# A change to a kernel

A Trainium2 kernel in raw Bass. Each change is traced through the code before it is run; then its result is given, and at the end why.

## The inputs

From the reference program:

~~~python
kernel_name = 'mk_prb_d1_jaxref_r8_3d02a6'
~~~

The reference program's inputs, by name, type and shape:

~~~text
L0_attn_x: float32 [2, 2048, 128]
L0_attn_W_in: float32 [128, 512]
L0_attn_b_in: float32 [512]
L0_attn_W_x: float32 [256, 32]
L0_attn_b_x: float32 [32]
L0_attn_W_dt: float32 [256, 256]
L0_attn_b_dt: float32 [256]
L0_attn_W_out: float32 [256, 128]
L0_attn_b_out: float32 [128]
L0_attn_A_log: float32 [256, 16]
L0_attn_D_param: float32 [256]
L0_ffn_router_w: float32 [128, 8]
L0_ffn_router_b: float32 [8]
L0_ffn_routed_w1: float32 [8, 128, 64]
L0_ffn_routed_w3: float32 [8, 128, 64]
L0_ffn_routed_w2: float32 [8, 64, 128]
L0_ffn_shared_w1: float32 [2, 128, 64]
L0_ffn_shared_w3: float32 [2, 128, 64]
L0_ffn_shared_w2: float32 [2, 64, 128]
~~~

## The kernel

This version passes the check below. Parts that the changes do not touch are left out, as marked.

~~~python
import concourse.bass as bass
from concourse import mybir
from contextlib import ExitStack
F32 = mybir.dt.float32
BF16 = mybir.dt.bfloat16
U32 = mybir.dt.uint32
ALU = mybir.AluOpType
ACT = mybir.ActivationFunctionType
EXP_LN_SET = "natural_log_exp_and_others"
P = 128
BATCH, SEQ, D = 2, 2048, 128
INNER, STATES = 256, 16
KD = INNER // P
EXPERTS, SHARED, H = 8, 2, 64
EPT = P // H
RT = EXPERTS // EPT
ET = (EXPERTS + SHARED) // EPT
CHUNK = 512
NT = CHUNK // P
CHUNKS = BATCH * SEQ // CHUNK
CPB = SEQ // CHUNK
PARTS = 3
BC = 2 * STATES
SPREAD = PARTS * (BC + EXPERTS)
EPS = 1e-5
BIG = 3.4028234e38
POOL_B = [s for s in range(STATES) if s % 2 == 1]
DVE_B = [s for s in range(STATES) if s not in POOL_B]
POOL_B_LAST = [5, 11]
C_RING, Y_RING, B_RING, BX_DVE_RING, BX_POOL_RING, H_RING = 4, 4, 4, 4, 4, 8
assert len(POOL_B) % BX_POOL_RING == 0 and len(DVE_B) % BX_DVE_RING == 0
N_FIRST, N_WEIGHTS, N_SMALL = 5, 11, 4 + PARTS
ACT_STEPS, DVE_STEPS = 2 * 4, 2 * 2
SLOT = {"T0": 6, "R0": 7, "Z0": 8, "Z1": 8, "Z2": 9, "Z3": 9, "O0": 10, "A0": 10, "X0": 11, "D0": 12, "O1": 12,
        "D1": 13, "A1": 13, "O2": 14, "O3": 14, "A2": 15, "A3": 16, "A4": 17, "M0": 19, "M1": 19,
        "G0": 20, "M2": 20, "G1": 21, "G2": 21, "M3": 21, "G3": 22, "M4": 22}
JOBS = list(SLOT)
JOB_BANKS = 3
while len(JOBS) % JOB_BANKS:
    JOBS.append("--")
BANK = {job: i % JOB_BANKS for i, job in enumerate(JOBS)}
LOAD_B, SPREAD_B, BX, DECAY, SCAN, LOAD_C, TIMES_C, SUM = 1, 0, -1, -3, -4, -4, -6, -8
STATS, RSTD, NORM, FINISH_Y, TOP2, DIFF, RATIO, TOTAL, GATES, SILU_XZ = 2, 2, 4, 7, 8, 8, 9, 10, 10, 10
SAVE_BC, REST_1, PART_2, REST_2, DTU, SILU_UP, RESIDUAL = 13, 13, 14, 15, 15, 19, 8
LOAD_X, LOAD_RESIDUAL, SEND = 6, 0, 15
class Chunk:
    def __init__(self, k, turn=None):
        self.k, self.turn, self.parity = k, turn, k % 2
    def __add__(self, d):
        return Chunk(self.k + d, self.turn)
    def count(self, per, more):
        v = per * self.k + more
        return v if self.turn is None else self.turn * (2 * per) + v
    @property
    def index(self):
        return self.count(1, 0)
    def since(self, k):
        return self.turn is not None or self.k >= k
    @property
    def pool_b(self):
        return POOL_B_LAST if self.turn is None and self.k == CHUNKS - 1 else POOL_B
    @property
    def dve_b(self):
        return [s for s in range(STATES) if s not in self.pool_b]
    @property
    def first(self):
        return self.turn is None and self.k == 0
    @property
    def real(self):
        return self.turn is not None or 0 <= self.k < CHUNKS
class Steps:
    def __init__(self):
        self.n, self.turn, self.per = 0, None, 0
    def next(self):
        self.n += 1
        return self.n if self.turn is None else self.turn * self.per + self.n
    def enter(self, turn, per):
        self.turn, self.per, self.base = turn, per, self.n
    def leave(self, turns):
        assert self.n - self.base == self.per, (self.n - self.base, self.per)
        self.n, self.turn = self.base + turns * self.per, None
def job_before(n, job):
    i = JOBS.index(job) - JOB_BANKS
    while True:
        m = n if i >= 0 else n + -1
        before = JOBS[i % len(JOBS)]
        if before == "--" or not job_lives(m, before):
            i -= JOB_BANKS
            if m.turn is None and m.k < 0:
                return None
            if i < -len(JOBS):
                return None
            continue
        return m, before
def job_lives(n, job):
    return n.turn is not None or (0 <= n.k - 2 < CHUNKS if job[0] == "O" else n.real)
def at_state(c, slot, ahead):
    return c + (slot + ahead) // STATES, (slot + ahead) % STATES
def mixed_layer_program(nc, x, W_in, b_in, W_x, b_x, W_dt, b_dt, W_out, b_out, A_log, D_param,
                        router_w, router_b, routed_w1, routed_w3, routed_w2,
# ... lines 101 to 104 left out
    with ctx:
        def sb(name, shape, dt=F32):
            return ctx.enter_context(nc.sbuf_tensor(name, shape, dt))
        def pb(name, shape):
            return ctx.enter_context(nc.psum_tensor(name, shape, F32))
        def sem(name):
            return ctx.enter_context(nc.semaphore(name))
        w_in = sb("w_in", [P, 2 * INNER])
        w_x3 = sb("w_x3", [P, KD, PARTS * BC])
# ... lines 114 to 116 left out
        w1 = sb("w1", [P, EXPERTS + SHARED, H])
# ... lines 118 to 121 left out
        bias_dt = sb("bias_dt", [P, KD])
# ... lines 123 to 125 left out
        a_log = sb("a_log", [P, KD, STATES])
        a_neg = sb("a_neg", [P, KD, STATES])
        ident = sb("ident", [P, P])
        selector = sb("selector", [SPREAD, STATES + RT, P], BF16)
# ... lines 130 to 157 left out
        xz = sb("xz", [P, 2, 2 * KD, CHUNK])
# ... lines 159 to 165 left out
        dtu = sb("dtu", [P, 2, KD, CHUNK])
# ... lines 167 to 169 left out
        h_ring = sb("h_ring", [P, KD, H_RING, CHUNK])
        bx_dve = sb("bx_dve", [P, BX_DVE_RING, KD, CHUNK])
        bx_pool = sb("bx_pool", [P, BX_POOL_RING, KD, CHUNK])
        b_sb = sb("b_sb", [P, B_RING, CHUNK])
# ... lines 174 to 176 left out
        decay_ps = pb("decay_ps", [P, KD, CHUNK])
        b_ps = pb("b_ps", [P, CHUNK])
# ... lines 179 to 181 left out
        s_weights = sem("weights_loaded")
        s_small = sem("small_loaded")
        s_selector = sem("selector_made")
# ... lines 185 to 211 left out
        s_silu = sem("silu_done")
# ... lines 213 to 218 left out
        s_parts = sem("parts_ready")
# ... lines 220 to 222 left out
        s_dt = sem("dt_ready")
        s_dtu = sem("dtu_ready")
# ... lines 225 to 227 left out
        s_Bps = sem("b_spread")
        s_Gps = sem("gate_spread")
        s_saved = sem("bc_saved")
        s_Bsb = [sem(f"b_loaded_{i}") for i in range(B_RING)]
# ... lines 232 to 247 left out
        block = ctx.enter_context(nc.Block())
        def whole_run(eng, main, steps=None, per=0, first=1, last=CHUNKS - 2):
            chunks = [Chunk(k) for k in range(-1, CHUNKS + 1)]
            pairs = (last - first + 1) // 2
# ... lines 252 to 263 left out
        def _(sp):
            def load_x(c):
                if c.since(2):
                    sp.wait_ge(s_xn, c.count(1, -1))
                sp.dma_start(x_t[:, c.parity], x_v[c.index]).then_inc(s_x[c.parity], 16)
            def load_residual(c):
                if c.since(1):
                    sp.wait_ge(s_sent, c.count(16, 0))
                sp.dma_start(x_res[:], x_v[c.index]).then_inc(s_res, 16)
            def send(c):
                sp.wait_ge(s_out, c.count(NT, NT))
                sp.dma_start(out_v[c.index], out_sb[:]).then_inc(s_sent, 16)
            def save_bc(n):
                sp.wait_ge(s_xdbl, n.count(1, 1))
                sp.dma_start(bc_rows[n.parity], rest[0:BC, :]).then_inc(s_saved, 16)
            def load_b(c, s):
                k = c.pool_b.index(s)
                if k == 0 and c.turn is None:
                    sp.wait_ge(s_saved, c.count(16, 16))
                if k >= B_RING or c.since(1):
                    sp.wait_ge(s_bxp, c.count(len(POOL_B), k + 1 - B_RING))
                sp.dma_start(b_sb[:, k % B_RING], bc_rows[c.parity, s:s + 1, :].to_broadcast([P, CHUNK])
                             ).then_inc(s_Bsb[k % B_RING], 16)
            def load_c(c, s):
                if s >= C_RING or c.since(1):
                    sp.wait_ge(s_hc, c.count(STATES, s + 1 - C_RING))
                sp.dma_start(c_sb[:, s % C_RING],
                             bc_rows[c.parity, STATES + s:STATES + s + 1, :].to_broadcast([P, CHUNK])
                             ).then_inc(s_Csb[s % C_RING], 16)
            def main(c):
                n = c + 1
                for slot in range(STATES):
                    if slot == SEND and (c + -1).real:
                        send(c + -1)
                    d, s = at_state(c, slot, LOAD_B)
                    if d.real and s in d.pool_b:
                        load_b(d, s)
                    d, s = at_state(c, slot, LOAD_C)
                    if d.real:
                        load_c(d, s)
                    if slot == SAVE_BC and n.real:
                        save_bc(n)
                    if slot == LOAD_X and (n + 1).real and (n + 1).since(2):
                        load_x(n + 1)
                    if slot == LOAD_RESIDUAL and (c + -1).real:
                        load_residual(c + -1)
            load_x(Chunk(0))
            sp.dma_start(ident[:], ident_c).then_inc(s_ident, 16)
            for dst, src in [
                (w_r[:], router_w), (w_in[:], W_in), (iota[:], iota_c),
                (w1[:, 0:EXPERTS, :], routed_w1.rearrange("e d h -> d e h")),
                (w1[:, EXPERTS:, :], shared_w1.rearrange("e d h -> d e h")),
            ]:
                sp.dma_start(dst, src).then_inc(s_first, 16)
            for dst, src in [
                (rows[:], rows_c), (part_mask[:], part_mask_c),
                (w_dt[:], W_dt.rearrange("(k p) n -> p k n", p=P)),
                (w3[:, 0:EXPERTS, :], routed_w3.rearrange("e d h -> d e h")),
                (w3[:, EXPERTS:, :], shared_w3.rearrange("e d h -> d e h")),
                (keep[:], keep_c), (d_par[:], D_param),
                (bias_out[:], b_out.rearrange("(a d) -> a d", a=1).to_broadcast([P, D])),
                (w_out[:], W_out.rearrange("(k p) n -> p k n", p=P)),
                (w2[:, 0:RT, :], routed_w2.rearrange("(j e) h d -> (e h) j d", e=EPT)),
                (w2[:, RT, :], shared_w2.rearrange("e h d -> (e h) d")),
            ]:
                sp.dma_start(dst, src).then_inc(s_weights, 16)
            load_x(Chunk(1))
            whole_run(sp, main, first=2, last=CHUNKS - 3)
            sp.wait_ge(s_sent, 16 * CHUNKS)
            sp.wait_ge(s_saved, 16 * CHUNKS)
        @block.gpsimd
        def _(pool):
            def inverse_deviation(n):
                pool.wait_ge(s_stats, n.count(1, 1))
                pool.tensor_tensor(minus_mean[:], mean_var[:, :, 0], minus_one[:], ALU.mult)
                pool.tensor_tensor(var_eps[:], mean_var[:, :, 1], eps[:], ALU.add).then_inc(s_vareps, 1)
                pool.wait_ge(s_vareps, n.count(1, 1))
                pool.tensor_tensor(rstd[:], var_eps[:], minus_half[:], ALU.pow).then_inc(s_rstd, 1)
                pool.wait_ge(s_rstd, n.count(1, 1))
                pool.tensor_tensor(shift[:], minus_mean[:], rstd[:], ALU.mult).then_inc(s_shift, 1)
            def wide(ap):
                return ap.unsqueeze(3).to_broadcast([P, NT, 2, EXPERTS])
            def second_less_first(n):
                pool.wait_ge(s_top, n.count(1, 1))
                pool.tensor_tensor(diff[:], top[:, :, 1], top[:, :, 0], ALU.subtract).then_inc(s_diff, 1)
                pool.tensor_copy(top_f[:], top_at[:, :, 0:2]).then_inc(s_diff, 1)
            def gates(n):
                pool.wait_ge(s_gate1, n.count(1, 1))
                pool.tensor_tensor(gate[:, :, 1], ratio[:], gate[:, :, 0], ALU.mult).then_inc(s_gate2, 1)
                pool.wait_ge(s_gate2, n.count(1, 1))
                pool.tensor_tensor(pick[:], pick[:], wide(gate[:]), ALU.mult).then_inc(s_pick, 1)
                pool.wait_ge(s_pick, n.count(1, 1))
                for q in range(PARTS):
                    ins = pool.tensor_tensor(gates3[:, :, q], pick[:, :, 0], pick[:, :, 1], ALU.add)
                ins.then_inc(s_gates, 1)
            def make_selectors():
                pool.wait_ge(s_weights, 16 * N_WEIGHTS)
                pool.tensor_copy(selector[:, 0:STATES], rows[:, 0:STATES].unsqueeze(2).to_broadcast([SPREAD, STATES, P])
                                 ).then_inc(s_selector, 1)
                pool.tensor_copy(selector[:, STATES:].rearrange("r j (e h) -> r (j e) h", e=EPT),
                                 rows[:, STATES:].unsqueeze(2).to_broadcast([SPREAD, EXPERTS, H])).then_inc(s_selector, 1)
            def dt_times_u(n):
                pool.wait_ge(s_dt, n.count(KD, KD))
                pool.tensor_tensor(dtu[:, n.parity], dt[:, n.parity], xz[:, n.parity, 0:KD],
                                   ALU.mult).then_inc(s_dtu, 1)
            def residual_plus_bias(c):
                pool.wait_ge(s_res, c.count(16, 16))
                pool.tensor_tensor(x_res[:], x_res[:], bias_out[:].unsqueeze(1).to_broadcast([P, NT, D]),
                                   ALU.add).then_inc(s_resid, 1)
            def bx(c, s):
                k = c.pool_b.index(s)
                if k == 0:
                    pool.wait_ge(s_dtu, c.count(1, 1))
                loads = len(POOL_B) // B_RING
                pool.wait_ge(s_Bsb[k % B_RING], c.count(16 * loads, 16 * (k // B_RING + 1)))
                before = (c.pool_b if k >= BX_POOL_RING else POOL_B)[k - BX_POOL_RING]
                if k >= BX_POOL_RING:
                    pool.wait_ge(s_scan, c.count(KD * STATES, KD * (before + 1)))
                elif c.since(1):
                    pool.wait_ge(s_scan, c.count(KD * STATES, KD * (before + 1 - STATES)))
                pool.tensor_tensor(bx_pool[:, k % BX_POOL_RING], dtu[:, c.parity],
                                   b_sb[:, k % B_RING].unsqueeze(1).to_broadcast([P, KD, CHUNK]),
                                   ALU.mult).then_inc(s_bxp, 1)
            def h_times_c(c, s):
                loads = STATES // C_RING
                pool.wait_ge(s_Csb[s % C_RING], c.count(16 * loads, 16 * (s // C_RING + 1)))
                pool.wait_ge(s_scan, c.count(KD * STATES, KD * (s + 1)))
                if s >= Y_RING or c.since(1):
                    pool.wait_ge(s_sum, c.count(STATES, s + 1 - Y_RING))
                pool.tensor_tensor(hc[:, s % Y_RING], h_ring[:, :, s % H_RING],
                                   c_sb[:, s % C_RING].unsqueeze(1).to_broadcast([P, KD, CHUNK]),
                                   ALU.mult).then_inc(s_hc, 1)
            def main(c):
                for slot in range(STATES):
                    n = c + 1
                    d, s = at_state(c, slot, BX)
                    if d.real and s in d.pool_b:
                        bx(d, s)
                    if slot == RSTD and n.real:
                        inverse_deviation(n)
                        if n.first:
                            make_selectors()
                    if slot == DIFF and n.real:
                        second_less_first(n)
                    if slot == GATES and n.real:
                        gates(n)
                    if slot == DTU and n.real:
                        dt_times_u(n)
                    d, s = at_state(c, slot, TIMES_C)
                    if d.real:
                        h_times_c(d, s)
                    if slot == RESIDUAL and (c + -1).real:
                        residual_plus_bias(c + -1)
            for q in range(PARTS):
                pool.dma_start(bias_x3[q * BC:(q + 1) * BC, :], b_x.rearrange("(n a) -> n a", a=1)
                               ).then_inc(s_biasx, 16)
            pool.memset(minus_half[:], -0.5).then_inc(s_half, 1)
# ... lines 421 to 425 left out
        def _(act):
            steps = Steps()
            def normalise(n):
                act.wait_ge(s_shift, n.count(1, 1))
                for t in range(NT):
                    ins = nc.scalar.activation(xn[:, t], x_t[:, n.parity, t], ACT.Identity,
                                               scale=rstd[:, t:t + 1], bias=shift[:, t:t + 1])
                ins.then_inc(s_xn, 1)
            def transposed_rows(n):
                act.wait_ge(s_T, n.count(1, 1))
                nc.scalar.copy(xn_t[:], job_ps[BANK["T0"]][:]).then_inc(s_xnT, 1)
            def decay_rates():
                act.wait_ge(s_small, 16 * N_SMALL)
                nc.scalar.activation(a_neg[:], a_log[:], ACT.Exp).then_inc(s_a, 1)
                act.wait_ge(s_a, 1)
                nc.scalar.activation(a_neg[:], a_neg[:], ACT.Copy, scale=-1.0).then_inc(s_a, 1)
            def input_projection(n, m):
                if m == 0 and n.since(2):
                    act.wait_ge(s_yz, n.count(1, -1))
                if m == 0 and n.first:
                    decay_rates()
                act.wait_ge(s_Z, n.count(2 * KD, m + 1))
                nc.scalar.activation(xz[:, n.parity, m], job_ps[BANK[f"Z{m}"]][:], ACT.Identity,
                                     bias=bias_in[:, m:m + 1]).then_inc(s_xz, 1)
            def expert_up(n, j):
                act.wait_ge(s_A, n.count(ET, j + 1))
                nc.scalar.copy(up[:, j], job_ps[BANK[f"A{j}"]][:]).then_inc(s_up, 1)
            def first_part(n):
                if n.first:
                    act.wait_ge(s_biasx, 16 * PARTS)
                    act.wait_ge(s_nobias, 1)
                act.wait_ge(s_X, n.count(1, 1))
                nc.scalar.activation(rest[:], job_ps[BANK["X0"]][0:SPREAD, :], ACT.Identity,
                                     bias=bias_x3[:, 0:1]).then_inc(s_xdbl, 1)
                act.wait_ge(s_xdbl, n.count(1, 1))
                nc.scalar.copy(part[:], rest[:]).then_inc(s_p1, 1)
            def second_part(n):
                act.wait_ge(s_r1, n.count(1, 1))
                nc.scalar.copy(part[:], rest[:]).then_inc(s_p2, 1)
            def softplus_begin(n, k):
                ps = job_ps[BANK[f"D{k}"]]
                act.wait_ge(s_D, n.count(KD, k + 1))
                nc.scalar.activation(soft[:, k], ps[:], ACT.Abs, bias=bias_dt[:, k:k + 1]).then_inc(s_act, 1)
                nc.scalar.activation(dt[:, n.parity, k], ps[:], ACT.Relu, bias=bias_dt[:, k:k + 1]).then_inc(s_relu, 1)
            def softplus_end(n, k):
                act.wait_ge(s_act, steps.next())
                nc.scalar.activation(soft[:, k], soft[:, k], ACT.Exp, scale=-1.0).then_inc(s_act, 1)
                act.wait_ge(s_act, steps.next())
                nc.scalar.activation(soft[:, k], soft[:, k], ACT.Ln, bias=1.0).then_inc(s_soft, 1)
            def silu_xz(n):
                act.wait_ge(s_xz, n.count(2 * KD, 2 * KD))
                nc.scalar.activation(xz[:, n.parity], xz[:, n.parity], ACT.Silu).then_inc(s_silu, 1)
                nc.scalar.preload_act_table_set(EXP_LN_SET)
            def silu_up(n):
                act.wait_ge(s_up, n.count(ET, ET))
                nc.scalar.activation(up[:], up[:], ACT.Silu).then_inc(s_upsilu, 1)
                nc.scalar.preload_act_table_set(EXP_LN_SET)
            def gate_ratio(n):
                act.wait_ge(s_diff, n.count(2, 2))
                nc.scalar.activation(ratio[:], diff[:], ACT.Exp).then_inc(s_ratio, 1)
                act.wait_ge(s_ratio, n.count(1, 1))
                nc.scalar.activation(total[:], ratio[:], ACT.Identity, bias=1.0).then_inc(s_total, 1)
            def decay(c, s):
                if s == 0 and c.first:
                    act.wait_ge(s_a, 2)
                for k in range(KD):
                    if s == 0:
                        act.wait_ge(s_dt, c.count(KD, k + 1))
                    if s > 0 or c.since(1):
                        act.wait_ge(s_scan, c.count(KD * STATES, KD * (s - 1) + k + 1))
                    nc.scalar.activation(decay_ps[:, k], dt[:, c.parity, k], ACT.Exp,
                                         scale=a_neg[:, k, s:s + 1]).then_inc(s_decay, 1)
            def evacuate(n, slot):
                for job in JOBS:
                    k = int(job[1]) if job in SLOT else None
                    if SLOT.get(job) != slot - 1:
                        continue
                    if job[0] == "T":
                        transposed_rows(n)
                    if job[0] == "Z":
                        input_projection(n, k)
                    if job[0] == "A":
                        expert_up(n, k)
                    if job[0] == "X":
                        first_part(n)
                    if job[0] == "D":
                        softplus_begin(n, k)
                        softplus_end(n, k)
            def main(c):
                n = c + 1
                for slot in range(STATES):
                    d, s = at_state(c, slot, DECAY)
                    if d.real:
                        decay(d, s)
                    if c.real:
                        evacuate(c, slot + STATES)
                        if slot + STATES == SILU_UP:
                            silu_up(c)
                    if n.real:
                        evacuate(n, slot)
                        if slot == NORM:
                            normalise(n)
                        if slot == RATIO:
                            gate_ratio(n)
                        if slot == PART_2:
                            second_part(n)
                        if slot == SILU_XZ:
                            silu_xz(n)
            small = [
                (bias_in[:], b_in),
                (bias_r[:], router_b.rearrange("(a d) -> a d", a=1).to_broadcast([P, EXPERTS])),
            ]
            small += [(w_x3[:, :, q * BC:(q + 1) * BC], W_x.rearrange("(k p) n -> p k n", p=P)) for q in range(PARTS)]
            small += [(bias_dt[:], b_dt), (a_log[:], A_log.rearrange("(k p) s -> p k s", p=P))]
            assert len(small) == N_SMALL
            for dst, src in small:
                act.dma_start(dst, src).then_inc(s_small, 16)
            nc.scalar.preload_act_table_set(EXP_LN_SET)
            whole_run(act, main, steps, ACT_STEPS)
        @block.vector
        def _(dve):
            V = nc.vector
            steps = Steps()
            def every_tile(ap):
                return ap.unsqueeze(1).to_broadcast([P, NT, EXPERTS])
            def norm_stats(n):
                loaded = 16 * (n.k // 2 + 1)
                dve.wait_ge(s_x[n.parity], loaded if n.turn is None else n.turn * 16 + loaded)
                for t in range(NT):
                    ins = V.bn_stats(stats[:, t], x_t[:, n.parity, t])
                ins.then_inc(s_dve, 1)
                dve.wait_ge(s_dve, steps.next())
                V.memset(seat[:], 0.0)
                for t in range(NT):
                    ins = V.bn_aggr(mean_var[:, t], stats[:, t])
                ins.then_inc(s_stats, 1)
            def route_top(n):
                if n.first:
                    dve.wait_ge(s_small, 16 * N_SMALL)
                    dve.wait_ge(s_first, 16 * N_FIRST)
                dve.wait_ge(s_R, n.count(1, 1))
                V.tensor_tensor(logits[:], job_ps[BANK["R0"]][:, 0:NT * EXPERTS].rearrange("p (t e) -> p t e", t=NT),
# ... lines 568 to 578 left out
            def first_gate(n):
                dve.wait_ge(s_total, n.count(1, 1))
                V.tensor_tensor(pick[:], iota[:].unsqueeze(1).unsqueeze(1).to_broadcast([P, NT, 2, EXPERTS]),
                                top_f[:].unsqueeze(3).to_broadcast([P, NT, 2, EXPERTS]), ALU.is_equal)
                V.reciprocal(gate[:, :, 0], total[:]).then_inc(s_gate1, 1)
            def take_part_1(n):
                if n.first:
                    dve.wait_ge(s_weights, 16 * N_WEIGHTS)
                dve.wait_ge(s_saved, n.count(16, 16))
                dve.wait_ge(s_p1, n.count(1, 1))
                V.scalar_tensor_tensor(rest[:], part[:], part_mask[:, 0:1], rest[:], ALU.mult, ALU.add).then_inc(s_r1, 1)
            def take_part_2(n):
                dve.wait_ge(s_p2, n.count(1, 1))
                V.scalar_tensor_tensor(parts[:, n.parity], part[:], part_mask[:, 1:2], rest[:],
                                       ALU.mult, ALU.add).then_inc(s_parts, 1)
            def softplus_sum(n, k):
                dve.wait_ge(s_soft, n.count(KD, k + 1))
                V.tensor_tensor(dt[:, n.parity, k], dt[:, n.parity, k], soft[:, k], ALU.add).then_inc(s_dt, 1)
            def hidden(n, j):
                if j == 0:
                    dve.wait_ge(s_upsilu, n.count(1, 1))
                dve.wait_ge(s_M, n.count(ET, j + 1))
                V.tensor_tensor(hid[:, n.parity, j], job_ps[BANK[f"M{j}"]][:], up[:, j], ALU.mult).then_inc(s_hid, 1)
            def gated(n, j):
                dve.wait_ge(s_Gps, n.count(RT, j + 1))
                dve.wait_ge(s_hid, n.count(ET, j + 1))
                V.tensor_tensor(hid[:, n.parity, j], job_ps[BANK[f"G{j}"]][:], hid[:, n.parity, j],
                                ALU.mult).then_inc(s_gated, 1)
            def bx(c, s):
                k = c.dve_b.index(s)
                if k == 0:
                    dve.wait_ge(s_dtu, c.count(1, 1))
                dve.wait_ge(s_Bps, c.count(len(DVE_B), k + 1))
                before = (c.dve_b if k >= BX_DVE_RING else DVE_B)[k - BX_DVE_RING]
                if k >= BX_DVE_RING:
                    dve.wait_ge(s_scan, c.count(KD * STATES, KD * (before + 1)))
                elif c.since(1):
                    dve.wait_ge(s_scan, c.count(KD * STATES, KD * (before + 1 - STATES)))
                V.tensor_tensor(bx_dve[:, k % BX_DVE_RING], b_ps[:].unsqueeze(1).to_broadcast([P, KD, CHUNK]),
                                dtu[:, c.parity], ALU.mult).then_inc(s_bxd, 1)
            def scan(c, s):
                if s in c.pool_b:
                    k, src, ring = c.pool_b.index(s), bx_pool, BX_POOL_RING
                    dve.wait_ge(s_bxp, c.count(len(POOL_B), k + 1))
                else:
                    k, src, ring = c.dve_b.index(s), bx_dve, BX_DVE_RING
                    dve.wait_ge(s_bxd, c.count(len(DVE_B), k + 1))
                if s % H_RING == 0:
                    extra = 0 if c.turn is None and c.k == CHUNKS - 1 else s // H_RING
                    dve.wait_ge(s_carry, c.count(STATES // H_RING, 1 + extra))
                if s >= H_RING or c.since(1):
                    dve.wait_ge(s_hc, c.count(STATES, s + 1 - H_RING))
                for d in range(KD):
                    dve.wait_ge(s_decay, c.count(KD * STATES, KD * s + d + 1))
                    V.tensor_tensor_scan(h_ring[:, d, s % H_RING], decay_ps[:, d], src[:, k % ring, d],
                                         carry[:, d, s:s + 1], ALU.mult, ALU.add).then_inc(s_scan, 1)
            def keep_carry(c, s):
                dve.wait_ge(s_scan, c.count(KD * STATES, KD * (s + 1)))
                following = (c + 1).index
                V.tensor_scalar(carry[:, :, s + 1 - H_RING:s + 1], h_ring[:, :, :, CHUNK - 1],
                                keep[:, 0, bass.ds(following, 1)], keep[:, 1, bass.ds(following, 1)],
                                ALU.max, ALU.min).then_inc(s_carry, 1)
            def finish_y(c):
                dve.wait_ge(s_sum, c.count(STATES, STATES))
                for k in range(KD):
                    V.scalar_tensor_tensor(y_ps[:, k], xz[:, c.parity, k], d_par[:, k:k + 1], y_ps[:, k],
                                           ALU.mult, ALU.add).then_inc(s_skip, 1)
                dve.wait_ge(s_skip, c.count(KD, KD))
                V.tensor_tensor(yz[:], y_ps[:], xz[:, c.parity, KD:], ALU.mult).then_inc(s_yz, 1)
            def add_residual(c, t):
                dve.wait_ge(s_O, c.count(NT, t + 1))
                if t == 0:
                    dve.wait_ge(s_resid, c.count(1, 1))
                V.tensor_tensor(out_sb[:, t], job_ps[BANK[f"O{t}"]][:, 0:D], x_res[:, t], ALU.add).then_inc(s_out, 1)
# ... lines 653 to 671 left out
            def main(c):
                n = c + 1
                for slot in range(STATES):
# ... lines 675 to 688 left out
                    for t in range(NT):
                        if slot == SLOT[f"O{t}"] + 1 and (c + -1).real:
                            add_residual(c + -1, t)
            V.memset(bias_x3[PARTS * BC:SPREAD, :], 0.0).then_inc(s_nobias, 1)
            V.memset(carry[:], 0.0).then_inc(s_carry, 1)
            whole_run(dve, main, steps, DVE_STEPS)
        @block.tensor
        def _(pe):
            mm = nc.tensor.matmul
            def bank_for(n, job):
                found = job_before(n, job)
                if found:
                    m, before = found
                    kind, j = before[0], int(before[1])
                    if kind == "T":
                        pe.wait_ge(s_xnT, m.count(1, 1))
                    elif kind == "R":
                        pe.wait_ge(s_logits, m.count(1, 1))
                    elif kind == "Z":
                        pe.wait_ge(s_xz, m.count(2 * KD, j + 1))
                    elif kind == "A":
                        pe.wait_ge(s_up, m.count(ET, j + 1))
                    elif kind == "O":
                        pe.wait_ge(s_out, m.count(NT, j + 1 - 2 * NT))
                    elif kind == "X":
                        pe.wait_ge(s_xdbl, m.count(1, 1))
                    elif kind == "D":
                        pe.wait_ge(s_relu, m.count(KD, j + 1))
                    elif kind == "M":
                        pe.wait_ge(s_hid, m.count(ET, j + 1))
                    elif kind == "G":
                        pe.wait_ge(s_gated, m.count(RT, j + 1))
                return job_ps[BANK[job]]
            def project_out(c, t, ps):
                if t == 0:
                    pe.wait_ge(s_gated, c.count(RT, RT))
                    pe.wait_ge(s_hid, c.count(ET, ET))
                    pe.wait_ge(s_yz, c.count(1, 1))
                tile = slice(t * P, (t + 1) * P)
                for j in range(ET):
                    mm(ps[:, 0:D], hid[:, c.parity, j, tile], w2[:, j], start=(j == 0), stop=False)
                for k in range(KD):
                    ins = mm(ps[:, 0:D], yz[:, k, tile], w_out[:, k], start=False, stop=(k == KD - 1))
                ins.then_inc(s_O, 1)
            def front_job(n, job):
                ps = bank_for(n, job)
                u = xz[:, n.parity]
                kind, j = job[0], int(job[1])
                if kind == "T" and n.first:
                    pe.wait_ge(s_ident, 16)
                if kind == "R" and n.first:
                    pe.wait_ge(s_first, 16 * N_FIRST)
                if kind == "X" and n.first:
                    pe.wait_ge(s_small, 16 * N_SMALL)
                if kind == "D" and n.first:
                    pe.wait_ge(s_weights, 16 * N_WEIGHTS)
                if kind == "G" and n.first:
                    pe.wait_ge(s_selector, 2)
                if kind == "T":
                    pe.wait_ge(s_xn, n.count(1, 1))
                    for t in range(NT):
                        ins = nc.tensor.transpose(ps[:, t * P:(t + 1) * P], xn[:, t], ident[:])
                    ins.then_inc(s_T, 1)
                if kind == "R":
                    pe.wait_ge(s_xnT, n.count(1, 1))
                    for t in range(NT):
                        ins = mm(ps[:, t * EXPERTS:(t + 1) * EXPERTS], xn_t[:, t * P:(t + 1) * P], w_r[:],
                                 start=True, stop=True)
                    ins.then_inc(s_R, 1)
                if kind == "Z":
                    mm(ps[:], w_in[:, j * P:(j + 1) * P], xn_t[:], start=True, stop=True).then_inc(s_Z, 1)
                if kind == "A":
                    mm(ps[:], w1[:, EPT * j:EPT * (j + 1)], xn_t[:], start=True, stop=True).then_inc(s_A, 1)
                if kind == "O":
                    project_out(n + -2, j, ps)
                if kind == "X":
                    pe.wait_ge(s_silu, n.count(1, 1))
                    pe.wait_ge(s_gates, n.count(1, 1))
                    for k in range(KD):
                        mm(ps[0:PARTS * BC, :], w_x3[:, k], u[:, k], start=(k == 0), stop=(k == KD - 1))
                    for t in range(NT):
                        ins = mm(ps[PARTS * BC:SPREAD, t * P:(t + 1) * P],
                                 gates3[:, t].rearrange("p q e -> p (q e)"), ident[:], start=True, stop=True)
                    ins.then_inc(s_X, 1)
                if kind == "D":
                    for k in range(KD):
                        ins = mm(ps[:], w_dt[:, k, j * P:(j + 1) * P], u[:, k], start=(k == 0), stop=(k == KD - 1))
                    ins.then_inc(s_D, 1)
                if kind == "M":
                    mm(ps[:], w3[:, EPT * j:EPT * (j + 1)], xn_t[:], start=True, stop=True).then_inc(s_M, 1)
                if kind == "G":
                    pe.wait_ge(s_parts, n.count(1, 1))
                    mm(ps[:], selector[:, STATES + j], parts[:, n.parity], start=True, stop=True).then_inc(s_Gps, 1)
            def spread_b(c, s):
                k = c.dve_b.index(s)
                if k == 0:
                    pe.wait_ge(s_parts, c.count(1, 1))
                if k > 0 or c.since(1):
                    pe.wait_ge(s_bxd, c.count(len(DVE_B), k))
                mm(b_ps[:], selector[:, s], parts[:, c.parity], start=True, stop=True).then_inc(s_Bps, 1)
            def sum_states(c, s):
                pe.wait_ge(s_hc, c.count(STATES, s + 1))
                if s == 0 and c.since(1):
                    pe.wait_ge(s_yz, c.count(1, 0))
                for d in range(KD):
                    ins = mm(y_ps[:, d], ident[:], hc[:, s % Y_RING, d], start=(s == 0), stop=(s == STATES - 1))
                ins.then_inc(s_sum, 1)
            def jobs(n, slot):
                for job in JOBS:
                    if SLOT.get(job) == slot and job_lives(n, job):
                        front_job(n, job)
            def main(c):
                for slot in range(STATES):
                    d, s = at_state(c, slot, SUM)
                    if d.real and s > 0:
                        sum_states(d, s)
                    e, i = at_state(c, slot, SPREAD_B)
                    if e.real and i in e.dve_b:
                        spread_b(e, i)
                    jobs(c, slot + STATES)
                    jobs(c + 1, slot)
                    if d.real and s == 0:
                        sum_states(d, s)
            whole_run(pe, main, first=2, last=CHUNKS - 3)
_INS = ["L0_attn_x", "L0_attn_W_in", "L0_attn_b_in", "L0_attn_W_x", "L0_attn_b_x", "L0_attn_W_dt", "L0_attn_b_dt",
# ... lines 814 to 816 left out
def _constants(np):
# ... lines 818 to 831 left out
    iota = np.tile(np.arange(EXPERTS, dtype=np.float32), (P, 1))
    return [("ident", np.eye(P, dtype=np.float32)), ("rows", rows), ("part_mask", mask), ("iota", iota),
            ("keep", keep)]
def kernel(**inputs):
# ... lines 836 to 843 left out
    for name, a in list(data.items()) + _constants(_np):
        a = _np.ascontiguousarray(a)
        arrays[f"in_{name}_dram"] = a
        args.append(nc.dram_tensor(f"in_{name}_dram", a.shape, mybir.dt.from_np(a.dtype), kind="ExternalInput").ap())
    args.append(nc.dram_tensor("bc_rows", (2, BC, CHUNK), F32, kind="Internal").ap())
    args.append(nc.dram_tensor("out_dram", (BATCH, SEQ, D), F32, kind="ExternalOutput").ap())
# ... lines 850 to 853 left out
~~~

## The check

Each version is built for the chip and then run in the instruction-level simulator with its race detector on. The run must end, and the outputs must be finite and agree with the reference within bounds. A version can fail by a data race, a semaphore race, a deadlock, NaN or inf, wrong values, a read of memory that it has not written, or a refusal by the build. The simulator fills memory that was never written with NaN and refuses most reads of bytes that still belong to an earlier tile.

## Change 1, to the kernel above

~~~diff
--- before.py
+++ after.py
@@ -24,12 +24,13 @@
 SPREAD = PARTS * (BC + EXPERTS)
 EPS = 1e-5
 BIG = 3.4028234e38
-POOL_B = [s for s in range(STATES) if s % 2 == 1]
+POOL_B = [1, 3, 5, 7, 10, 12, 14]
 DVE_B = [s for s in range(STATES) if s not in POOL_B]
 POOL_B_LAST = [5, 11]
-C_RING, Y_RING, B_RING, BX_DVE_RING, BX_POOL_RING, H_RING = 4, 4, 4, 4, 4, 8
-assert len(POOL_B) % BX_POOL_RING == 0 and len(DVE_B) % BX_DVE_RING == 0
-N_FIRST, N_WEIGHTS, N_SMALL = 5, 11, 4 + PARTS
+C_RING, Y_RING, B_RING, BX_DVE_RING, BX_POOL_RING, H_RING = 4, 4, 2, 3, 2, 8
+assert 2 * len(POOL_B) % BX_POOL_RING == 0 and 2 * len(DVE_B) % BX_DVE_RING == 0
+assert 2 * len(POOL_B) % B_RING == 0
+N_FIRST, N_WEIGHTS, N_SMALL = 3, 13 + PARTS, 4
 ACT_STEPS, DVE_STEPS = 2 * 4, 2 * 2
 SLOT = {"T0": 6, "R0": 7, "Z0": 8, "Z1": 8, "Z2": 9, "Z3": 9, "O0": 10, "A0": 10, "X0": 11, "D0": 12, "O1": 12,
         "D1": 13, "A1": 13, "O2": 14, "O3": 14, "A2": 15, "A3": 16, "A4": 17, "M0": 19, "M1": 19,
@@ -41,7 +42,7 @@
 BANK = {job: i % JOB_BANKS for i, job in enumerate(JOBS)}
 LOAD_B, SPREAD_B, BX, DECAY, SCAN, LOAD_C, TIMES_C, SUM = 1, 0, -1, -3, -4, -4, -6, -8
 STATS, RSTD, NORM, FINISH_Y, TOP2, DIFF, RATIO, TOTAL, GATES, SILU_XZ = 2, 2, 4, 7, 8, 8, 9, 10, 10, 10
-SAVE_BC, REST_1, PART_2, REST_2, DTU, SILU_UP, RESIDUAL = 13, 13, 14, 15, 15, 19, 8
+SAVE_BC, REST_1, PART_2, REST_2, DTU, SILU_UP, RESIDUAL = 13, 13, 14, 15, (14, 15), 19, 8
 LOAD_X, LOAD_RESIDUAL, SEND = 6, 0, 15
 class Chunk:
     def __init__(self, k, turn=None):
@@ -68,6 +69,11 @@
     @property
     def real(self):
         return self.turn is not None or 0 <= self.k < CHUNKS
+def ring_slot(c, per, k, ring):
+    return (per * c.k + k) % ring
+def ring_fills(c, per, k, ring):
+    fills = (per * c.k + k) // ring + 1
+    return fills if c.turn is None else c.turn * (2 * per // ring) + fills
 class Steps:
     def __init__(self):
         self.n, self.turn, self.per = 0, None, 0
@@ -282,8 +288,9 @@
                     sp.wait_ge(s_saved, c.count(16, 16))
                 if k >= B_RING or c.since(1):
                     sp.wait_ge(s_bxp, c.count(len(POOL_B), k + 1 - B_RING))
-                sp.dma_start(b_sb[:, k % B_RING], bc_rows[c.parity, s:s + 1, :].to_broadcast([P, CHUNK])
-                             ).then_inc(s_Bsb[k % B_RING], 16)
+                i = ring_slot(c, len(POOL_B), k, B_RING)
+                sp.dma_start(b_sb[:, i], bc_rows[c.parity, s:s + 1, :].to_broadcast([P, CHUNK])
+                             ).then_inc(s_Bsb[i], 16)
             def load_c(c, s):
                 if s >= C_RING or c.since(1):
                     sp.wait_ge(s_hc, c.count(STATES, s + 1 - C_RING))
@@ -311,11 +318,12 @@
             sp.dma_start(ident[:], ident_c).then_inc(s_ident, 16)
             for dst, src in [
                 (w_r[:], router_w), (w_in[:], W_in), (iota[:], iota_c),
-                (w1[:, 0:EXPERTS, :], routed_w1.rearrange("e d h -> d e h")),
-                (w1[:, EXPERTS:, :], shared_w1.rearrange("e d h -> d e h")),
             ]:
                 sp.dma_start(dst, src).then_inc(s_first, 16)
             for dst, src in [
+                (w1[:, 0:EXPERTS, :], routed_w1.rearrange("e d h -> d e h")),
+                (w1[:, EXPERTS:, :], shared_w1.rearrange("e d h -> d e h")),
+                *[(w_x3[:, :, q * BC:(q + 1) * BC], W_x.rearrange("(k p) n -> p k n", p=P)) for q in range(PARTS)],
                 (rows[:], rows_c), (part_mask[:], part_mask_c),
                 (w_dt[:], W_dt.rearrange("(k p) n -> p k n", p=P)),
                 (w3[:, 0:EXPERTS, :], routed_w3.rearrange("e d h -> d e h")),
@@ -362,9 +370,9 @@
                                  ).then_inc(s_selector, 1)
                 pool.tensor_copy(selector[:, STATES:].rearrange("r j (e h) -> r (j e) h", e=EPT),
                                  rows[:, STATES:].unsqueeze(2).to_broadcast([SPREAD, EXPERTS, H])).then_inc(s_selector, 1)
-            def dt_times_u(n):
-                pool.wait_ge(s_dt, n.count(KD, KD))
-                pool.tensor_tensor(dtu[:, n.parity], dt[:, n.parity], xz[:, n.parity, 0:KD],
+            def dt_times_u(n, k):
+                pool.wait_ge(s_dt, n.count(KD, k + 1))
+                pool.tensor_tensor(dtu[:, n.parity, k], dt[:, n.parity, k], xz[:, n.parity, k],
                                    ALU.mult).then_inc(s_dtu, 1)
             def residual_plus_bias(c):
                 pool.wait_ge(s_res, c.count(16, 16))
@@ -373,16 +381,16 @@
             def bx(c, s):
                 k = c.pool_b.index(s)
                 if k == 0:
-                    pool.wait_ge(s_dtu, c.count(1, 1))
-                loads = len(POOL_B) // B_RING
-                pool.wait_ge(s_Bsb[k % B_RING], c.count(16 * loads, 16 * (k // B_RING + 1)))
+                    pool.wait_ge(s_dtu, c.count(KD, KD))
+                i, loads = ring_slot(c, len(POOL_B), k, B_RING), ring_fills(c, len(POOL_B), k, B_RING)
+                pool.wait_ge(s_Bsb[i], loads * 16)
                 before = (c.pool_b if k >= BX_POOL_RING else POOL_B)[k - BX_POOL_RING]
                 if k >= BX_POOL_RING:
                     pool.wait_ge(s_scan, c.count(KD * STATES, KD * (before + 1)))
                 elif c.since(1):
                     pool.wait_ge(s_scan, c.count(KD * STATES, KD * (before + 1 - STATES)))
-                pool.tensor_tensor(bx_pool[:, k % BX_POOL_RING], dtu[:, c.parity],
-                                   b_sb[:, k % B_RING].unsqueeze(1).to_broadcast([P, KD, CHUNK]),
+                pool.tensor_tensor(bx_pool[:, ring_slot(c, len(POOL_B), k, BX_POOL_RING)], dtu[:, c.parity],
+                                   b_sb[:, i].unsqueeze(1).to_broadcast([P, KD, CHUNK]),
                                    ALU.mult).then_inc(s_bxp, 1)
             def h_times_c(c, s):
                 loads = STATES // C_RING
@@ -401,14 +409,14 @@
                         bx(d, s)
                     if slot == RSTD and n.real:
                         inverse_deviation(n)
-                        if n.first:
-                            make_selectors()
                     if slot == DIFF and n.real:
                         second_less_first(n)
                     if slot == GATES and n.real:
                         gates(n)
-                    if slot == DTU and n.real:
-                        dt_times_u(n)
+                        if n.first:
+                            make_selectors()
+                    if slot in DTU and n.real:
+                        dt_times_u(n, DTU.index(slot))
                     d, s = at_state(c, slot, TIMES_C)
                     if d.real:
                         h_times_c(d, s)
@@ -474,7 +482,9 @@
                 nc.scalar.activation(soft[:, k], soft[:, k], ACT.Ln, bias=1.0).then_inc(s_soft, 1)
             def silu_xz(n):
                 act.wait_ge(s_xz, n.count(2 * KD, 2 * KD))
-                nc.scalar.activation(xz[:, n.parity], xz[:, n.parity], ACT.Silu).then_inc(s_silu, 1)
+                u, z = xz[:, n.parity, 0:KD], xz[:, n.parity, KD:]
+                nc.scalar.activation(u, u, ACT.Silu).then_inc(s_silu, 1)
+                nc.scalar.activation(z, z, ACT.Silu).then_inc(s_silu, 1)
                 nc.scalar.preload_act_table_set(EXP_LN_SET)
             def silu_up(n):
                 act.wait_ge(s_up, n.count(ET, ET))
@@ -521,22 +531,21 @@
                         evacuate(c, slot + STATES)
                         if slot + STATES == SILU_UP:
                             silu_up(c)
+                    if n.real and slot == PART_2:
+                        second_part(n)
                     if n.real:
                         evacuate(n, slot)
                         if slot == NORM:
                             normalise(n)
                         if slot == RATIO:
                             gate_ratio(n)
-                        if slot == PART_2:
-                            second_part(n)
                         if slot == SILU_XZ:
                             silu_xz(n)
             small = [
                 (bias_in[:], b_in),
                 (bias_r[:], router_b.rearrange("(a d) -> a d", a=1).to_broadcast([P, EXPERTS])),
+                (bias_dt[:], b_dt), (a_log[:], A_log.rearrange("(k p) s -> p k s", p=P)),
             ]
-            small += [(w_x3[:, :, q * BC:(q + 1) * BC], W_x.rearrange("(k p) n -> p k n", p=P)) for q in range(PARTS)]
-            small += [(bias_dt[:], b_dt), (a_log[:], A_log.rearrange("(k p) s -> p k s", p=P))]
             assert len(small) == N_SMALL
             for dst, src in small:
                 act.dma_start(dst, src).then_inc(s_small, 16)
@@ -607,21 +616,23 @@
             def bx(c, s):
                 k = c.dve_b.index(s)
                 if k == 0:
-                    dve.wait_ge(s_dtu, c.count(1, 1))
+                    dve.wait_ge(s_dtu, c.count(KD, KD))
                 dve.wait_ge(s_Bps, c.count(len(DVE_B), k + 1))
                 before = (c.dve_b if k >= BX_DVE_RING else DVE_B)[k - BX_DVE_RING]
                 if k >= BX_DVE_RING:
                     dve.wait_ge(s_scan, c.count(KD * STATES, KD * (before + 1)))
                 elif c.since(1):
                     dve.wait_ge(s_scan, c.count(KD * STATES, KD * (before + 1 - STATES)))
-                V.tensor_tensor(bx_dve[:, k % BX_DVE_RING], b_ps[:].unsqueeze(1).to_broadcast([P, KD, CHUNK]),
+                V.tensor_tensor(bx_dve[:, ring_slot(c, len(DVE_B), k, BX_DVE_RING)], b_ps[:].unsqueeze(1).to_broadcast([P, KD, CHUNK]),
                                 dtu[:, c.parity], ALU.mult).then_inc(s_bxd, 1)
             def scan(c, s):
                 if s in c.pool_b:
-                    k, src, ring = c.pool_b.index(s), bx_pool, BX_POOL_RING
+                    k = c.pool_b.index(s)
+                    bx_s = bx_pool[:, ring_slot(c, len(POOL_B), k, BX_POOL_RING)]
                     dve.wait_ge(s_bxp, c.count(len(POOL_B), k + 1))
                 else:
-                    k, src, ring = c.dve_b.index(s), bx_dve, BX_DVE_RING
+                    k = c.dve_b.index(s)
+                    bx_s = bx_dve[:, ring_slot(c, len(DVE_B), k, BX_DVE_RING)]
                     dve.wait_ge(s_bxd, c.count(len(DVE_B), k + 1))
                 if s % H_RING == 0:
                     extra = 0 if c.turn is None and c.k == CHUNKS - 1 else s // H_RING
@@ -630,7 +641,7 @@
                     dve.wait_ge(s_hc, c.count(STATES, s + 1 - H_RING))
                 for d in range(KD):
                     dve.wait_ge(s_decay, c.count(KD * STATES, KD * s + d + 1))
-                    V.tensor_tensor_scan(h_ring[:, d, s % H_RING], decay_ps[:, d], src[:, k % ring, d],
+                    V.tensor_tensor_scan(h_ring[:, d, s % H_RING], decay_ps[:, d], bx_s[:, d],
                                          carry[:, d, s:s + 1], ALU.mult, ALU.add).then_inc(s_scan, 1)
             def keep_carry(c, s):
                 dve.wait_ge(s_scan, c.count(KD * STATES, KD * (s + 1)))
@@ -738,9 +749,7 @@
                     pe.wait_ge(s_ident, 16)
                 if kind == "R" and n.first:
                     pe.wait_ge(s_first, 16 * N_FIRST)
-                if kind == "X" and n.first:
-                    pe.wait_ge(s_small, 16 * N_SMALL)
-                if kind == "D" and n.first:
+                if kind == "A" and j == 0 and n.first:
                     pe.wait_ge(s_weights, 16 * N_WEIGHTS)
                 if kind == "G" and n.first:
                     pe.wait_ge(s_selector, 2)
@@ -762,7 +771,7 @@
                 if kind == "O":
                     project_out(n + -2, j, ps)
                 if kind == "X":
-                    pe.wait_ge(s_silu, n.count(1, 1))
+                    pe.wait_ge(s_silu, n.count(2, 1))
                     pe.wait_ge(s_gates, n.count(1, 1))
                     for k in range(KD):
                         mm(ps[0:PARTS * BC, :], w_x3[:, k], u[:, k], start=(k == 0), stop=(k == KD - 1))
~~~

### Trace

1. The diff, hunk by hunk.
 - Constants: `POOL_B` gets 7 states, so `DVE_B` has 9. B_RING=2, BX_DVE_RING=3, BX_POOL_RING=2. N_FIRST=3, N_WEIGHTS=16, N_SMALL=4. `DTU` becomes (14, 15).
 - `ring_slot` and `ring_fills` are new. `load_b`, Pool `bx`, DVE `bx` and `scan` use them on b_sb, s_Bsb, bx_pool and bx_dve.
 - SP loads: w1 and w_x3 move to s_weights. ACT keeps 4 small loads.
 - `dt_times_u` is split per k, so s_dtu counts KD per chunk.
 - `make_selectors` moves from slot RSTD=2 to slot GATES=10, after `gates(n)`.
 - `silu_xz` splits into u and z. X waits for s_silu at 2n+1.
 - `second_part` moves ahead of `evacuate(n, slot)`.
 - PE: the s_small wait before X and the s_weights wait before D go. A0 waits for s_weights.

2. Do the load counts match? s_first covers w_r, w_in and iota: 3. s_weights covers 2 w1, 3 w_x3 and the 11 old ones: 16, so 256 is reached only when all have landed. s_small covers bias_in, bias_r, bias_dt and a_log: 4. The old value `4 + PARTS` was 7 and matched its list too.

3. Do the readers still wait? PE reads w_in in Z (slot 8), after R0's `s_first` wait. It reads w1 first in A0 (slot 10), behind the new wait. w_x3 is read in X0 (slot 11) and w_dt in D0 (slot 12), both later on the same queue. ACT reads bias_in after `decay_rates()`, which waits for 64, and bias_dt after that. Closed.

4. Ring places of Pool. The writer of global fill g=7c+k uses slot g%2. Chunk 0: slots 0,1,0,1,0,1,0. Chunk 1 starts at g=7, slot 1. One loop turn is 14 fills, a multiple of 2, so the static slot holds. Chunk 7, k=0: g=49, slot 1, fills 25; slot 1 had 24 fills from g=1..47. k=1: g=50, slot 0, fills 26, after 25 even ones. In a turn, `2 * per // ring` is 7 fills per slot. The reload waits for `s_bxp` at 7c+k-1, which is fill g-2 consumed. Closed, and each s_Bsb has one DMA in flight.

5. bx_pool reuse. For k=0, `before` is POOL_B[-2]=12 of the previous chunk, global fill g-2, same slot. For chunk 7, k=0: g=49 against 47, both slot 1. The s_scan waits cover both d. Slots in time: bx(10) at slot 11 needs scan(5) from slot 9; bx(14) at slot 15 needs scan(10) from slot 14; bx(3) at slot 4 needs the earlier scan(14) from slot 2. No cycle there.

6. bx_dve: slot (9c+k)%3 = k%3, 18 fills per turn, a multiple of 3. Normal chunk: k=3 (state 6) needs scan(0); k=5 (state 9) needs scan(4). Both scans belong to earlier slots. Last chunk: `dve_b` is 0,1,2,3,4,6,7,8,9,10,12,13,14,15. State 3 has k=3 and needs scan(0). With the printed offsets BX=-1 and SCAN=-4, both sit in slot 4. If DVE issues bx first, it waits on its own later scan and hangs. The order is in omitted `main` lines 675-688, so this remains a possibility only.

7. dtu halves. Pool waits `s_dt` at 2n+1, then 2n+2, and reads dt and xz at that k. dt follows D, which follows X's s_silu wait for the u half. Both `bx` functions wait for 2c+2. Closed for the readers. The Pool wait at slot 14 needs only the first softplus sum, whose D0 PE issues at slot 12. `scan` and `h_times_c` have slack there.

8. Does anything wait for z's silu? No wait names 2n+2. `finish_y` waits for s_sum, which comes through s_hc, s_scan and s_decay. The decay activation stands later on ACT than z's silu, and the Trainium skill's PSUM page states that the ScalarE queue is strict FIFO with increments on completion. u and z are disjoint, so there is no read-after-write between them. X's 2n+1 is met exactly by u's increment. Closed.

9. `second_part` ahead of slot 14's evacuation: that evacuation is D1. It needs s_r1 from DVE, which needs s_p1 from slot 12's first part, already issued, and s_saved from SP. part and rest are not touched by D1. Closed.

10. `load_b` inside the loop has no `s_saved` wait. SP's `send` at slot 15 waits for s_out. With the printed slots, the O3 `add_residual` (slot 15) is later on DVE than `take_part_1` (REST_1=13), which waits for `s_saved`. The first state of POOL_B is still 1, loaded at slot 0. Unchanged and closed, as far as the printed slots show.

11. selector: who writes it before the first read? Pool's two `tensor_copy` instructions, increments to s_selector. The only wait is `if kind == "G" and n.first: pe.wait_ge(s_selector, 2)`, and G0 has slot 20, that is slot 4 of main(0). But `spread_b(0, 0)` runs at slot 0 of main(0) and reads `selector[:, s]` with s=0. Its waits: k==0, so s_parts at 1; k>0 is false and since(1) is false, so no s_bxd wait.

12. Does s_parts imply the copies? Backwards: s_parts comes from `take_part_2`, which waits s_p2 (ACT), which waits s_r1 (DVE: s_weights, s_saved, s_p1), which comes from `first_part`, which waits s_X. X waits s_silu and `s_gates`. Earlier, the selectors stood at slot 2 of main(-1), ahead of the gates, so s_gates carried them in Pool's order. Now `gates(n)` increments s_gates first, and `make_selectors()` follows it. s_gates at 1 says nothing about the later copies.

13. Is there another edge from Pool? The next Pool event is s_dtu, from slots 14 and 15. Its first waiter is DVE `bx(0,0)`; with BX=-1 that is slot 1 of main(0), and it also waits s_Bps, which `spread_b(0,0)` itself produces. PE in main(-1) waits in `bank_for` only on ACT or DVE semaphores. ACT waits on Pool through s_shift and s_diff, both before the gates. s_biasx and s_nobias come from the preamble. SP's `save_bc` waits for s_xdbl. The omitted parts of `route_top` lie in front of the gates in the data flow, and no printed line gives an edge after the copies.

14. So Pool's write of selector[:, 0:16] and PE's first read of selector[:, 0] are unordered. In time the parts chain includes a DRAM save, so the values may well be right. Later `spread_b` calls follow s_bxd and hence s_dtu, and G has its own wait. The exposed pair is the first one.

15. Weighing: the missing order on selector holds on every schedule and is met at chunk 0. The self-wait of step 6 would come at chunk 7 and rests on an omitted line. A late copy would give a read of unwritten memory, but the chain behind s_parts is long. The forecast is a data race between Pool's selector copy and PE's first `spread_b`.

Verdict before the run: it fails with a data race (chance of passing: 12 in 100).

### Result

The version failed with a data race.

~~~text
RaceCondition: Single-core race (core 0)
READ(selector) without proper synchronization with prior op WRITE(selector) which is Pool instruction #23, but this READ is only synchronized with Pool instructions through #22.
Prior Instruction I-550 :  PL TensorCopy wait:S[weights_loaded]>=256 out=[dt.bfloat16@selector_set:[[2560, 120], [1, 2048]]] in=[dt.float32@rows_set:[[24, 120], [1, 16], [0, 128]]]  update:S[selector_made]++1
Current Instruction I-3125 :  PE Matmult wait:S[parts_ready]>=1 out=[dt.float32@b_ps_set:[[512, 128], [1, 512]]] in=[dt.bfloat16@parts_set:[[1024, 120], [1, 512]], dt.bfloat16@selector_set:[[2560, 120], [1, 128]]] start_tensor_calc=True stop_tensor_calc=True tile_size=(128, 128) tile_position=(0, 0)  update:S[b_spread]++1
~~~

## Trying a fix

Steps 11 to 14 found it: READ(selector) by PE I-3125 is the first `spread_b`, waiting only on parts_ready>=1; WRITE(selector), Pool #23 (I-550), updates selector_made after the gates. PE is ordered only through #22, so the first reader needs `s_selector`.

~~~diff
--- before.py
+++ after.py
@@ -793,4 +793,6 @@
                 if k == 0:
                     pe.wait_ge(s_parts, c.count(1, 1))
+                    if c.first:
+                        pe.wait_ge(s_selector, 2)
                 if k > 0 or c.since(1):
                     pe.wait_ge(s_bxd, c.count(len(DVE_B), k))
~~~

PE now waits for both selector copies before chunk 0's first `spread_b`; later reads follow in its queue. The copies need only `s_weights` and earlier Pool work, all independent of this matmul, so no cycle arises. The count 2 matches the two increments. The remaining risk is step 6: in the last chunk DVE `bx(3)` needs `scan(0)` in the same slot, and the order rests on left-out lines. A pass is likely. Chance of passing: 82 in 100.

The patched version passed the check.

The run confirms that ordering both selector copies before chunk 0's first `spread_b` removes the race and that no second fault stops this version; it was not run on a chip. The patch cures the fault and keeps the whole change. A count of 1 would cover what `spread_b` reads; 2 also covers G's columns, so the older wait at G is now redundant. Giving up the new slot of `make_selectors()` would be another place to mend.

## Why change 1 failed

The rule is that another engine's write must be ordered before the read, by a wait on its semaphore or through a chain of other waits. The race detector enforces it, and the Trainium skill's architecture overview calls unsynchronised access to the same memory a real hazard. Before the change, the copies' place ahead of the gates on Pool protected the read. A chip is exposed too: a late copy would feed PE stale bytes. Whether timing would expose it is not run.

The trace in hindsight. The forecast before the first run was right. Steps 11 to 13 decided it, and they hold.

Step 9 is incomplete: slot 14 evacuates A1 as well as D1, since both have slot 13 in `SLOT`. A1 only copies into `up` and does not touch `part` or `rest`, so the step's conclusion stands.

Step 6 rested on left-out lines of DVE's `main`. State 3 of the last chunk needs `scan(0)` in the same slot 4, and the patched version keeps that arithmetic and ends its run, so the feared self-wait is absent. Step 10 leaned partly on the same left-out lines; the patched version raises no fault there. Step 14's remark that the values may well be right is not run.

To carry over. When an initialisation is moved past an instruction whose semaphore other engines wait on, list every reader of the initialised buffer and check that the first one on each engine, not only the one with the explicit wait, still has a path from the write.
